# A change to a kernel

A Trainium2 kernel in raw Bass. Each change is traced through the code before it is run; then its result is given, and at the end why.

## The inputs

The reference program's inputs, by name, type and shape:

~~~text
x: float32 [4, 512, 256]
cond_1024: float32 [4, 256]
L0_cond_ln1_w: float32 [256]
L0_cond_ln1_b: float32 [256]
L0_cond_ln2_w: float32 [256]
L0_cond_ln2_b: float32 [256]
L0_cond_gamma_qkv: float32 [768]
L0_cond_gamma_attn_out: float32 [256]
L0_cond_w_qkv: float32 [256, 768]
L0_cond_b_qkv: float32 [768]
L0_cond_w_proj: float32 [256, 256]
L0_cond_b_proj: float32 [256]
L0_cond_w_fc1: float32 [256, 1024]
L0_cond_b_fc1: float32 [1024]
L0_cond_w_fc2: float32 [1024, 256]
L0_cond_b_fc2: float32 [256]
L0_cond_w_ada: float32 [256, 1536]
L0_cond_b_ada: float32 [1536]
L0_cond_gamma1: float32 [256]
L0_cond_gamma2: float32 [256]
~~~

## The kernel

This version passes the check below. Parts that the changes do not touch are left out, as marked.

~~~python
from contextlib import ExitStack
import concourse.bass as bass
from concourse import mybir
F32 = mybir.dt.float32
F32R = mybir.dt.float32r
I32 = mybir.dt.int32
ALU = mybir.AluOpType
ACT = mybir.ActivationFunctionType
AX = mybir.AxisListType
P = 128
B, N, C, H = 4, 512, 256, 16
D = C // H
MLP = 4 * C
KT = C // P
TT = N // P
NT = B * TT
G = 4
# ... lines 18 to 24 stand in the diff
GELU_SCALE = 0.7978845608028654
RSQRT_SEED = 1597463007.0
QROWS, MROWS = 3 * D, 2
# ... lines 28 to 31 left out
NCOLS = sum(n for _, n in COLS.values())
ROW_BV, ROW_GV, ROW_BP, ROW_B2 = range(4)
TROW_G1, TROW_GO, TROW_G2, TROW_AMSA, TROW_AMLP = range(5)
# ... lines 35 to 61 stand in the diff
    def count(*key):
        counts[key] = counts.get(key, 0) + 1
        return counts[key]
    def do(kind, *args):
        plan.append((kind, args))
    def fill(kind, *args, lo="pool", part=0, parts=1):
        if parts > 1:
            m = MATMULS[kind]
            do("part", kind, args, len(fills), m * part // parts, m * (part + 1) // parts)
            if part < parts - 1:
                return None
        eng = "act" if kind in ("turn1", "turn2", "qk", "maxrow", "fc1") else "dve"
        f = {"kind": kind, "args": args, "n": len(fills), "slot": len(fills) % RING,
             "eng": eng, "count": count("took", eng), "parted": parts > 1}
        if kind in ("turn1", "turn2", "qk"):
            f["split"] = count("split") - 1
            f["lo"], f["lo_count"] = lo, count("lo", lo)
        if kind == "fc1":
# ... lines 80 to 103 stand in the diff
    do("silu_wide")
    do("wq_lo")
    do("lo", fills[-1])
# ... lines 107 to 110 left out
    for t in range(TT):
        fill("v", 0, t)
    do("v_place", 0)
# ... lines 114 to 146 stand in the diff
            for t in range(TT):
                at(t0 + AHEAD["v"][t], "v", nb, t)
            for mt in range(2):
                for which in range(2):
                    at(t0 + AHEAD[f"qk{mt}"][which], "qk", nb, which, mt)
                at(t0 + AHEAD[f"qk_rows{mt}"][0], "qk_rows", nb, mt)
            at(t0 + AHEAD["residual1"][0], "residual1", nb)
# ... lines 154 to 199 stand in the diff
            position, _, kind, args = held.pop(0)
        else:
            timed.sort()
            position, _, kind, args = timed.pop(0)
        is_fill = kind in ("turn1", "turn2", "qk", "v", "proj", "fc1", "fc2", "max", "maxrow", "gate", "ada")
        if opened and is_fill:
            held.append((position, 0, kind, args))
# ... lines 207 to 219 stand in the diff
                at(position + k * FC2_EVERY, "more", kind, args, k)
        elif kind == "more":
            kind, args, k = args
            fill(kind, *args, part=k, parts=FC2_PARTS)
# ... lines 224 to 237 stand in the diff
def block_program(nc, x, cols, rows, trows, w_qkv, w_proj, w_fc1, w_fc2, w_ada, out):
    plan, fills = make_plan()
    def find(kind, *args):
        for f in fills:
            if f["kind"] == kind and f["args"] == args:
                return f
        raise KeyError((kind, args))
    with ExitStack() as ctx:
        def sb(name, shape, dt=F32):
            return ctx.enter_context(nc.sbuf_tensor(name, shape, dt))
        def sem(name):
            return ctx.enter_context(nc.semaphore(name))
# ... lines 250 to 254 left out
        QA = sb("QA", [P, H // 2, N], F32R)
        KA = sb("KA", [P, H // 2, N], F32R)
        QK = sb("QK", [P, 2, 2, N], F32R)
        PB = sb("PB", [P, 2, GH, N])
        VA = sb("VA", [P, TT, H, 2 * D])
        HT = sb("HT", [P, 2, KT, N], F32R)
        AH = sb("AH", [P, 2, KT, N], F32R)
        FULL = sb("FULL", [P, 2, N])
        NRM = sb("NRM", [P, TT, C])
        OS = sb("OS", [P, N])
        OC = sb("OC", [P, KT, N])
        LC = sb("LC", [P, KT, N])
# ... lines 267 to 274 left out
        VT = sb("VT", [P, TT, C])
# ... lines 276 to 283 stand in the diff
        adab1 = sb("adab1", [P, 12])
        silu = sb("silu", [P, 2 * B])
        tnh = sb("tnh", [P, 2 * B])
        LA = sb("LA", [P, 2, KT, B])
        LB = sb("LB", [P, 2, KT, B])
        lt = sb("lt", [P, KT, B])
        st6 = sb("st6", [P, TT, 6])
        mv = sb("mv", [P, TT, 2])
        ve = sb("ve", [P, TT])
        rs = sb("rs", [P, TT])
        rt = sb("rt", [P, TT])
        nmr = sb("nmr", [P, TT])
        with nc.sbuf_tensor("w_adaraw", [P, KT, 6 * C], F32) as w_adaraw, \
                nc.sbuf_tensor("silu_wide", [P, KT, B, P], F32) as silu_wide:
# ... lines 298 to 304 left out
        ST = [ctx.enter_context(nc.psum_tensor(f"ST{i}", [P, 2, N], F32)) for i in range(2)]
        SM = [ctx.enter_context(nc.psum_tensor(f"SM{i}", [P, N], F32)) for i in range(RING)]
        O = ctx.enter_context(nc.psum_tensor("O", [P, N], F32))
# ... lines 308 to 317 left out
        filled = sem("filled")
        rel = {"act": sem("act_took"), "dve": sem("dve_took")}
        stats_done, aggregated = sem("stats_done"), sem("aggregated")
        affine = sem("affine")
        seeded = sem("seeded")
        normed = {"pool": sem("pool_normed"), "dve": sem("dve_normed")}
        split = {"pool": sem("pool_split"), "dve": sem("dve_split")}
        qk_in = [sem("qk_in0"), sem("qk_in1")]
        mrow_in = [sem("mrow_in0"), sem("mrow_in1")]
        maxed = sem("maxed")
        v_biased, v_ready = sem("v_biased"), sem("v_ready")
        scored, exped, valued = sem("scored"), sem("exped"), sem("valued")
        o_copied, o_in = sem("o_copied"), sem("o_in")
        recip, attn_hi = sem("recip"), sem("attn_hi")
        attn_full = {"pool": sem("pool_attn_full"), "dve": sem("dve_attn_full")}
        attn_split = {"pool": sem("pool_attn_split"), "dve": sem("dve_attn_split")}
        gate_raw, gate_ready = sem("gate_raw"), sem("gate_ready")
        biased = sem("biased")
        x2_ready = sem("x2_ready")
        g_mid, g_tanh, g_full = map(sem, ("g_mid", "g_tanh", "g_full"))
        u_ready = {"pool": sem("pool_u_ready"), "dve": sem("dve_u_ready")}
# ... lines 339 to 344 stand in the diff
            if i == 0:
# ... lines 346 to 357 left out
        def write_gelu_lo(e, f):
            b, half, i = f["args"]
            u = [gelu_output(b, half)[:, k, 2 * i:2 * i + 2, :] for k in range(2)]
            e.wait_ge(g_full, f["gelu"] + 1)
            e.tensor_tensor(u[1], gelu_buffers(f)[1], u[0].bitcast(F32), ALU.subtract).then_inc(u_ready[f["ulo"]], 1)
# ... lines 363 to 370 stand in the diff
            e.tensor_tensor(OC[:, T, cs], OC[:, T, cs], LC[:, T, cs], ALU.mult).then_inc(attn_full[x["eng"]], 1)
        def divide_lo(e, x):
            T, cs = x["T"], slice(x["c"] * HALF, (x["c"] + 1) * HALF)
            e.wait_ge(attn_hi, x["n"] + 1)
# ... lines 375 to 400 stand in the diff
        def wait_division(e, sems, upto):
            for eng in sems:
# ... lines 403 to 409 stand in the diff
            for kind, a in plan:
# ... lines 411 to 430 left out
                if kind == "load_mlp":
                    sp.wait_ge(filled, find("ada", 1)["n"] + 1)
                    sp.wait_ge(filled, find("gate", B - 1, 1)["n"] + 1)
                    sp.dma_start(w_1raw[:, :, :], w_fc1.rearrange("(k p) n -> p k n", p=P)).then_inc(w1_in, 16)
                    sp.dma_start(w_2raw[:, :, :], w_fc2.rearrange("(k p) n -> p k n", p=P)).then_inc(w2_in, 16)
# ... lines 436 to 442 stand in the diff
                            for blk, hl in enumerate(parts):
                                sp.dma_start(
# ... lines 445 to 466 stand in the diff
                    sp.wait_ge(y_ready, k + 1)
                    sp.dma_start(out[b, t * P:(t + 1) * P, :], X[:, k, :]).then_inc(y_out, 16)
            sp.wait_ge(y_out, 16 * NT)
        @block.tensor
        def _(pe):
# ... lines 472 to 480 left out
            for kind, a in plan:
                if kind == "part" or kind == "fill" and not a[0]["parted"]:
# ... lines 483 to 501 left out
                    elif what == "gate":
# ... lines 503 to 506 left out
                        for k in range(KT):
# ... lines 508 to 518 stand in the diff
                        for k in range(KT):
                            wait_lo(pe, find("turn1", b, k))
# ... lines 521 to 523 left out
                    elif what == "v":
                        b, t = args
                        pe.wait_ge(wq_split, 1)
                        for k in range(KT):
                            wait_lo(pe, find("turn1", b, k))
# ... lines 529 to 556 stand in the diff
                            mm = products(ps[:, e * HALF:(e + 1) * HALF], lambda l, k: (w1_h, w1_l)[l][:, k, c0:c0 + P],
                                          lambda r, k: AH[:, r, k, half * HALF:(half + 1) * HALF],
                                          KT, 0, 3 * KT)
                    elif what == "fc2":
# ... lines 561 to 565 left out
                        mm = products(ps[:, 0:C], lambda l, k: u[:, l, k, c0:c0 + P],
                                      lambda r, k: (w2_h, w2_l)[r][:, k, :], FN, lo, hi)
                    if last_part:
# ... lines 569 to 602 stand in the diff
            for kind, a in plan:
                if kind == "setup":
                    act.wait_ge(cols_in, 16)
                    act.activation(tnh[:, :], col("cond", 0, 2 * B), ACT.Tanh, scale=0.5).then_inc(tanh_c, 1)
                    act.wait_ge(wq_in, 16)
                    act.activation(wqkv_h[:, :, :], w_qraw, ACT.Copy).then_inc(wq_hi, 1)
                if kind == "fill" and a[0]["eng"] == "act":
# ... lines 610 to 612 left out
                    if what in ("turn1", "turn2", "qk"):
                        if f["split"] >= 2:
                            wait_lo(act, next(x for x in fills if x.get("split") == f["split"] - 2))
                        if what == "qk":
# ... lines 617 to 619 left out
                            elif b >= 1:
                                act.wait_ge(qk_in[1], 16 * 12 * b)
# ... lines 622 to 643 stand in the diff
                        for x in reversed(fills[:f["n"]]):
# ... lines 645 to 651 stand in the diff
                                mm = act.activation(dst[:, e, :], ps[:, e * HALF:(e + 1) * HALF], func,
                                                    bias=col("fc1_b", 2 * i + e))
                        mm.then_inc(rel["act"], 1)
# ... lines 655 to 660 left out
                if kind == "scores":
# ... lines 662 to 665 left out
                    if s >= 2:
                        act.wait_ge(valued, s - 1)
                    act.activation(PB[:, s % 2, 2 * half:2 * half + 2, :], ST[half][:, :, :],
# ... lines 669 to 678 stand in the diff
                    raw, h, _l = weight_parts(i)
                    act.activation(h, raw, ACT.Copy).then_inc(w_hi, 1)
                if kind == "attn_hi":
                    x = a[0]
# ... lines 683 to 694 stand in the diff
                dve.wait_ge(dve_seq, done[0])
            def take(f):
                dve.wait_ge(filled, f["n"] + 1)
                return SM[f["slot"]]
            for kind, a in plan:
# ... lines 700 to 709 left out
                if kind == "fill" and a[0]["eng"] == "dve":
# ... lines 711 to 732 left out
                    elif what == "v":
# ... lines 734 to 736 left out
                        if b >= 1:
# ... lines 738 to 754 stand in the diff
                                ins = dve.tensor_copy(msv[:, :, half, 0, :], nmv[:, :, half, :])
                            link(ins)
# ... lines 757 to 759 left out
                            ins.then_inc(maxed, 1)
                    elif what == "proj":
                        b, t = args
# ... lines 763 to 783 stand in the diff
                if kind == "gelu_b":
                    f = a[0]
                    q = f["gelu"]
                    dve.wait_ge(rel["act"], f["count"])
# ... lines 788 to 820 left out
                if kind == "lo":
# ... lines 822 to 828 stand in the diff
                    if m == 0:
# ... lines 830 to 861 stand in the diff
                    divide(dve, a[0])
                if kind == "attn_lo" and a[0]["eng"] == "dve":
                    divide_lo(dve, a[0])
        @block.gpsimd
        def _(pool):
            seq = [0]
            def link(ins):
                seq[0] += 1
                ins.then_inc(pool_seq, 1)
                pool.wait_ge(pool_seq, seq[0])
            def lo(dst, full, hi):
                return pool.tensor_tensor(dst, full, hi.bitcast(F32), ALU.subtract)
            for kind, a in plan:
                if kind == "setup":
# ... lines 876 to 879 left out
                    pool.memset(MR[:, :].bitcast(F32), 1.0).then_inc(consts, 1)
                    pool.memset(VA[:, :, :, :], 1.0).then_inc(pool_seq, 1)
                    seq[0] += 1
# ... lines 883 to 899 stand in the diff
                    pool.wait_ge(w_hi, a[0] + 1)
                    raw, h, l = weight_parts(a[0])
                    lo(l, raw, h).then_inc(w_split, 1)
                if kind == "fill":
                    f = a[0]
                    what, args = f["kind"], f["args"]
# ... lines 906 to 912 stand in the diff
                            pool.wait_ge(trows_in, 16)
# ... lines 914 to 918 left out
                        pool.tensor_tensor(GATE[:, b, m, :], GATE[:, b, m, :], TR[:, TROW_G2 if m else TROW_G1, :],
                                           ALU.mult).then_inc(gate_ready, 1)
                if kind == "v_place":
# ... lines 922 to 928 stand in the diff
                                           VT[:, t, :].rearrange("p (h d) -> p h d", h=H),
                                           RW[:, ROW_GV, :].rearrange("p (h d) -> p h d", h=H),
                                           ALU.mult).then_inc(v_ready, 1)
# ... lines 932 to 968 left out
    ins = {k: nc.dram_tensor("in_" + k, v.shape, F32, kind="ExternalInput").ap() for k, v in arrays.items()}
# ... lines 970 to 973 left out
~~~

## The check

Each version is built for the chip and then run in the instruction-level simulator with its race detector on. The run must end, and the outputs must be finite and agree with the reference within bounds. A version can fail by a data race, a semaphore race, a deadlock, NaN or inf, wrong values, a read of memory that it has not written, or a refusal by the build. The simulator fills memory that was never written with NaN and refuses most reads of bytes that still belong to an earlier tile. The race detector takes semaphore waits and drains, with what follows from them, as order. Queue order serves between TensorE's matmuls and transposes, except in the row-tile case below; on another engine it does not order a compute instruction's write after an earlier compute instruction's read, whatever the distance. It also counts as data races, when nothing orders them, two engines on one PSUM bank and 32-partition quadrant, reads included; two matmuls from different row tiles of one tiling mode into one bank and quadrant; and two Pool instructions in which different Q7 cores both read or both write the same 16 partitions, the cores being counted from each operand's start partition. A wait on an engine's compute instruction covers its earlier compute instructions. Most reads of SBUF or PSUM bytes last written under another tensor's name are refused, padding included.

## Change 1, to the kernel above

~~~diff
--- before.py
+++ after.py
@@ -18,7 +18,8 @@
 GH = H // G
 FN = MLP // P
 HALF = N // 2
-STEPS = B * G * TT
+HB = 2 * B
+STEPS = HB * G * 2
 RING = 3
 EPS = 1e-6
 GELU_CUBIC = 0.044715
@@ -35,27 +36,26 @@
 SH_MSA, SC_MSA, G_MSA, SH_MLP, SC_MLP, G_MLP = range(6)
 MATMULS = {"qk": 3 * KT, "v": 3 * KT, "proj": 3 * KT, "fc1": 6 * KT, "fc2": 3 * FN}
 AHEAD = {
-    "turn1": (0.1, 0.5), "v": (1.1, 1.6, 2.1, 2.6), "qk0": (4.2, 4.7), "qk1": (15.1, 15.6),
-    "residual1": (3.9,), "qk_rows0": (7.99,), "qk_rows1": (16.9,)}
-STATS1, LN1 = (11.2, 11.4, 11.6, 11.8), 11.9
+    "turn1": (0.1, 0.5), "v": (1.1, 1.6, 2.1, 2.6), "qk0": (4.2, 4.7), "qk1": (14.3, 14.8),
+    "residual1": (12.5,), "qk_rows0": (12.4,), "qk_rows1": (15.9,)}
+STATS1, LN1 = (12.1, 12.3, 12.5, 12.7), 12.9
 BEHIND = {
-    "proj": (3.1, 3.35, 3.6, 3.85), "stats": (3.2, 3.45, 3.7, 3.95), "ln2": (4.0,),
-    "turn2": (5.4, 5.8), "residual2": (7.0,),
-    "fc1": (6.3, 7.1, 7.6, 8.3, 10.7, 11.1, 11.6, 12.3), "fc2": (9.4, 10.2, 13.6, 14.5)}
-GELU = (0.35, 0.7, 1.0)
-FC2_PARTS, FC2_EVERY = 3, 0.3
-RECIP = ((12.3, 12.8), (17.2, 17.7))
-DIVIDE = ((12.9, 13.4), (17.5, 18.0))
-ATTN_HI = ((13.3, 13.8), (17.9, 18.4))
-ATTN_LO = ((13.5, 14.0), (18.0, 18.5))
-GATES = (0.7, 1.2, 1.7, 2.3, 3.1, 3.7, 4.2, 5.2)
-ADA1, RESIDUAL_0, LOAD_MLP = 5.7, 8.0, 8.5
-WEIGHTS = (6.9, 11.9, 12.9, 13.9, 14.9)
-TAIL = {"proj": (3.0, 3.1, 3.2, 3.3), "ln2": (3.5,), "turn2": (4.0, 4.1), "residual2": (4.5,),
-        "fc1": (5.0, 5.5, 6.0, 7.0, 8.0, 9.0, 10.0, 11.0), "fc2": (9.9, 10.9, 14.0, 14.1)}
-TAIL_GELU = (0.6, 0.9, 1.2)
-MAXES, MAXROW = 3.0, 3.3
-TAIL_DVE_LO = tuple((B - 1) * FN + i for i in range(0, FN, 2))
+    "recip": (-2.5, 1.0), "divide": (-1.9, 1.3), "attn_hi": (-1.5, 1.6), "attn_lo": (-1.4, 1.7),
+    "proj": (2.2, 2.5), "stats": (2.3, 2.6), "ln2": (2.8,), "turn2": (3.7,), "residual2": (4.2,),
+    "fc1": (4.2, 4.7, 5.2, 5.7), "fc2": (7.0, 7.8)}
+GELU = (0.35, 0.5, 0.9)
+TAIL = {
+    "recip": (-2.5, 1.0), "divide": (-1.9, 1.1), "attn_hi": (-1.5, 1.2), "attn_lo": (-1.4, 1.3),
+    "proj": (2.2, 2.5), "stats": (2.3, 2.6), "ln2": (2.8,), "turn2": (3.7,), "residual2": (4.2,),
+    "fc1": (4.2, 4.7, 5.2, 5.7), "fc2": (7.0, 7.8)}
+TAIL_GELU = (0.35, 0.7, 1.1)
+FC2_PARTS, FC2_EVERY = 3, 0.06
+GATES = (0.7, 1.1, 1.5, 1.9, 2.4, 2.9, 3.4, 3.9)
+ADA1, RESIDUAL_0, LOAD_MLP = 4.4, 6.0, 4.8
+WEIGHTS = (5.0, 7.5, 8.5, 9.5, 10.5)
+SCORES1, VALUES = 0.33, 0.67
+MAX_START, MAXES, MAXROW = -0.7, 2.0, 1.36
+TAIL_DVE_LO = tuple(HB * FN // 2 - i for i in (4, 2))
 def make_plan():
     plan, fills = [], []
     counts = {}
@@ -80,24 +80,25 @@
             f["gelu"] = count("gelu") - 1
             f["ulo"] = "dve" if f["gelu"] in TAIL_DVE_LO else "pool"
             f["ulo_count"] = count("ulo", f["ulo"])
-            f["buffer"] = f["gelu"] % 2 if args[0] < B - 1 else 2 + f["gelu"] % 4
+            f["buffer"] = f["gelu"] % 2 if args[:2] < (B - 1, 1) else 2 + f["gelu"] % 4
         fills.append(f)
         plan.append(("fill", (f,)))
         return f
     def maxes(n):
-        b, g = divmod(n, G)
-        return [("max", b, g, j, t) for t in range(TT) for j in range(GH)]
-    def stats(m, b):
-        for t in range(TT):
+        return [("max", n, j, t) for t in range(2) for j in range(GH)]
+    def stats(m, b, tiles):
+        for t in tiles:
             do("stats", m, b, t)
-    def norm_tokens(m, b, eng="pool"):
-        do("ln", {"m": m, "b": b, "n": count("ln") - 1, "eng": eng, "count": count("ln", eng)})
-    def division(b, T, c, eng="pool"):
+    def norm_tokens(m, b, tiles, eng="pool"):
+        do("ln", {"m": m, "b": b, "tiles": tiles, "n": count("ln") - 1, "eng": eng,
+                  "count": count("ln", eng), "stats": counts.get("stats", 0) + len(tiles)})
+        counts["stats"] = counts.get("stats", 0) + len(tiles)
+    def division(b, c, T, eng="pool"):
         return {"b": b, "T": T, "c": c, "eng": eng, "count": count("division", eng),
                 "n": count("division") - 1}
     do("setup")
-    stats(0, 0)
-    norm_tokens(0, 0, "dve")
+    stats(0, 0, range(TT))
+    norm_tokens(0, 0, range(TT), "dve")
     fill("ada", 0)
     fill("turn1", 0, 0)
     fill("turn1", 0, 1, lo="dve")
@@ -114,33 +115,31 @@
     fill("qk", 0, 0, 1)
     fill("qk", 0, 1, 1)
     do("qk_rows", 0, 1)
-    stats(0, 1)
-    norm_tokens(0, 1)
+    stats(0, 1, range(TT))
+    norm_tokens(0, 1, range(TT))
     gates = [("gate", b, m) for b in range(B) for m in range(2)]
     for m in maxes(0):
         fill(*m)
-    fill("maxrow", 0, 0)
+    fill("maxrow", 0)
     timed = []
     def at(position, kind, *args):
-        timed.append((position, len(timed), kind, args))
+        timed.append((position, count("timed"), kind, args))
     for s in range(STEPS):
-        b, i = divmod(s, G * TT)
-        n, kt = divmod(s, TT)
+        n, kp = divmod(s, 2)
         at(s, "scores", s, 0)
-        at(s + 1 / 3, "scores", s, 1)
+        at(s + SCORES1, "scores", s, 1)
         if s >= 1:
-            at(s + 2 / 3, "values", s - 1)
-        if i == 0 and b >= 1:
-            at(s + 2 / 3, "v_place", b)
-        if kt == 0 and s >= 1:
-            at(s + 2 / 3, "attn_out", n - 1)
-        if kt == 0 and n + 1 < B * G:
+            at(s + VALUES, "values", s - 1)
+        if s % (4 * G) == 0 and s >= 1:
+            at(s + VALUES, "v_place", s // (4 * G))
+        if kp == 0 and s >= 1:
+            at(s + VALUES, "attn_out", n - 1)
+        if kp == 0 and n + 1 < HB * G:
             for k, m in enumerate(maxes(n + 1)):
-                at(s + (k + 0.5) * MAXES / (GH * TT), *m)
-            at(s + MAXROW, "maxrow", *divmod(n + 1, G))
+                at(s + MAX_START + (k + 0.5) * MAXES / (2 * GH), *m)
+            at(s + MAXROW, "maxrow", n + 1)
     for b in range(B):
-        t0 = b * G * TT
-        nb, pb = b + 1, b - 1
+        t0, nb = b * 4 * G, b + 1
         if nb < B:
             for k in range(KT):
                 at(t0 + AHEAD["turn1"][k], "turn1", nb, k)
@@ -154,46 +153,33 @@
         if nb + 1 < B:
             for t in range(TT):
                 at(t0 + STATS1[t], "stats", 0, nb + 1, t)
-            at(t0 + LN1, "norm_tokens", 0, nb + 1)
-        if b == 0:
-            for k, g in enumerate(gates):
-                at(GATES[k], *g)
-            at(ADA1, "ada", 1)
-            at(RESIDUAL_0, "residual1", 0)
-            at(LOAD_MLP, "load_mlp")
-            for k in range(5):
-                at(WEIGHTS[k], "weights", k)
-        for T in range(2):
-            for c in range(2):
-                if (b, T) < (B - 1, 1):
-                    at(t0 + RECIP[T][c], "recip", b, T, c)
-                    at(t0 + DIVIDE[T][c], "divide", b, T, c)
-        if pb >= 0:
-            for t in range(TT):
-                at(t0 + BEHIND["proj"][t], "proj", pb, t)
-                at(t0 + BEHIND["stats"][t], "stats", 1, pb, t)
-                at(t0 + BEHIND["fc2"][t], "fc2", pb, t)
-            at(t0 + BEHIND["ln2"][0], "norm_tokens", 1, pb)
-            for k in range(KT):
-                at(t0 + BEHIND["turn2"][k], "turn2", pb, k)
-            at(t0 + BEHIND["residual2"][0], "residual2", pb)
-            for k in range(FN):
-                at(t0 + BEHIND["fc1"][k], "fc1", pb, k // 4, k % 4)
-    last = B - 1
-    for position, kind, *args in (
-            (0.0, "values", STEPS - 1), (0.1, "attn_out", B * G - 1),
-            (1.0, "recip", last, 1, 0), (1.1, "divide", last, 1, 0), (1.3, "recip", last, 1, 1),
-            (1.7, "divide", last, 1, 1), (TAIL["ln2"][0], "norm_tokens", 1, last, "dve"),
-            (TAIL["residual2"][0], "residual2", last)):
-        at(STEPS + position, kind, *args)
-    for t in range(TT):
-        at(STEPS + TAIL["proj"][t], "proj", last, t)
-        at(STEPS + TAIL["proj"][t] + 0.01, "stats", 1, last, t)
-        at(STEPS + TAIL["fc2"][t], "fc2", last, t)
-    for k in range(KT):
-        at(STEPS + TAIL["turn2"][k], "turn2", last, k)
-    for k in range(FN):
-        at(STEPS + TAIL["fc1"][k], "fc1", last, k // 4, k % 4)
+            at(t0 + LN1, "norm_tokens", 0, nb + 1, range(TT))
+    for k, g in enumerate(gates):
+        at(GATES[k], *g)
+    at(ADA1, "ada", 1)
+    at(RESIDUAL_0, "residual1", 0)
+    at(LOAD_MLP, "load_mlp")
+    for k in range(5):
+        at(WEIGHTS[k], "weights", k)
+    at(STEPS, "values", STEPS - 1)
+    at(STEPS + 0.1, "attn_out", HB * G - 1)
+    last = (B - 1, 1)
+    for b in range(B):
+        for c in range(2):
+            t0, when = (2 * b + c + 1) * 2 * G, TAIL if (b, c) == last else BEHIND
+            tiles = range(2 * c, 2 * c + 2)
+            for T in range(2):
+                at(t0 + when["recip"][T], "recip", b, c, T)
+                at(t0 + when["divide"][T], "divide", b, c, T)
+            for k, t in enumerate(tiles):
+                at(t0 + when["proj"][k], "proj", b, t)
+                at(t0 + when["stats"][k], "stats", 1, b, t)
+                at(t0 + when["fc2"][k], "fc2", b, t)
+            at(t0 + when["ln2"][0], "norm_tokens", 1, b, tiles, "dve" if (b, c) == last else "pool")
+            at(t0 + when["turn2"][0], "turn2", b, c)
+            at(t0 + when["residual2"][0], "residual2", b, c)
+            for k in range(FN // 2):
+                at(t0 + when["fc1"][k], "fc1", b, c, k)
     opened, held = None, []
     while timed or held:
         if held and not opened:
@@ -207,13 +193,13 @@
         elif kind == "norm_tokens":
             norm_tokens(*args)
         elif kind == "divide":
-            b, T, c = args
-            tail = (b, T) == (last, 1)
-            x = division(*args, eng="dve" if tail else "pool")
+            b, c, T = args
+            when = TAIL if (b, c) == last else BEHIND
+            x = division(*args, eng="dve" if (b, c, T) == (*last, 1) else "pool")
             do("divide", x)
-            at(position + 0.3 if tail else b * G * TT + ATTN_HI[T][c], "attn_hi", x)
-            at(position + 0.5 if tail else b * G * TT + ATTN_LO[T][c], "attn_lo", x)
-        elif kind == "fc2" and FC2_PARTS > 1 and args[0] < last:
+            at(position + when["attn_hi"][T] - when["divide"][T], "attn_hi", x)
+            at(position + when["attn_lo"][T] - when["divide"][T], "attn_lo", x)
+        elif kind == "fc2" and FC2_PARTS > 1 and (args[0], args[1] // 2) != last:
             opened = args
             fill(kind, *args, part=0, parts=FC2_PARTS)
             for k in range(1, FC2_PARTS):
@@ -224,14 +210,15 @@
             if k == FC2_PARTS - 1:
                 opened = None
         elif is_fill:
-            tail_lo = "dve" if (kind, args) == ("turn2", (last, 1)) else "pool"
+            tail_lo = "dve" if (kind, args) == ("turn2", last) else "pool"
             f = fill(kind, *args, lo=tail_lo)
             if tail_lo == "dve":
                 at(position + 0.1, "lo", f)
             if kind == "fc1":
+                after = TAIL_GELU if args[:2] == last else GELU
                 for k, name in enumerate(("gelu_b", "gelu_c", "gelu_d")):
-                    at(position + (TAIL_GELU if args[0] == last else GELU)[k], name, f)
-                at(position + (TAIL_GELU if args[0] == last else GELU)[2] + 0.02, "gelu_lo", f)
+                    at(position + after[k], name, f)
+                at(position + after[2] + 0.02, "gelu_lo", f)
         else:
             do(kind, *args)
     return plan, fills
@@ -276,8 +263,8 @@
         PT = sb("PT", [P, C])
         ident = sb("ident", [P, P])
         MR = sb("MR", [2 * GH, N], F32R)
-        nm = sb("nm", [P, TT, GH])
-        ms = sb("ms", [P, TT, 2 * GH], F32R)
+        nm = sb("nm", [P, 2, GH])
+        ms = sb("ms", [P, 2, 2 * GH], F32R)
         PC = sb("PC", [P, NCOLS])
         qkb = sb("qkb", [P, 4])
         qkg = sb("qkg", [P, 4])
@@ -339,6 +326,10 @@
         y_ready, y_out = sem("y_ready"), sem("y_out")
         def col(name, i, n=1):
             return PC[:, COLS[name][0] + i:COLS[name][0] + i + n]
+        def group(n):
+            return n // (2 * G), n // G % 2, n % G
+        def tokens(c):
+            return slice(c * HALF, (c + 1) * HALF)
         def half_rows(h):
             return 64 * (h % 2)
         def weight_parts(i):
@@ -363,8 +354,12 @@
         def split_tile(f):
             if f["kind"] == "qk":
                 return [QK[:, f["args"][1], i, :] for i in range(2)]
-            t = HT if f["kind"] == "turn1" else AH
-            return [t[:, i, f["args"][1], :] for i in range(2)]
+            if f["kind"] == "turn2":
+                return [AH[:, i, :, f["args"][1] * HALF:(f["args"][1] + 1) * HALF] for i in range(2)]
+            return [HT[:, i, f["args"][1], :] for i in range(2)]
+        def full_tile(f):
+            t = FULL[:, f["split"] % 2, :]
+            return t.rearrange("p (k n) -> p k n", k=KT) if f["kind"] == "turn2" else t
         def divide(e, x):
             T, cs = x["T"], slice(x["c"] * HALF, (x["c"] + 1) * HALF)
             e.wait_ge(recip, x["n"] + 1)
@@ -375,26 +370,28 @@
             e.wait_ge(attn_full[x["eng"]], x["count"])
             e.tensor_tensor(AH[:, 1, T, cs], OC[:, T, cs], AH[:, 0, T, cs].bitcast(F32),
                             ALU.subtract).then_inc(attn_split[x["eng"]], 1)
-        def newton(e, link):
+        def newton(e, link, x):
+            ts = slice(x["tiles"][0], x["tiles"][-1] + 1)
             for _ in range(3):
-                link(e.tensor_tensor(rt[:, :], rs[:, :], rs[:, :], ALU.mult))
-                link(e.tensor_tensor(rt[:, :], rt[:, :], ve[:, :], ALU.mult))
-                link(e.tensor_scalar(rt[:, :], rt[:, :], -0.5, 1.5, ALU.mult, ALU.add))
-                link(e.tensor_tensor(rs[:, :], rs[:, :], rt[:, :], ALU.mult))
-            link(e.tensor_tensor(nmr[:, :], mv[:, :, 0], rs[:, :], ALU.mult))
-            link(e.tensor_scalar(nmr[:, :], nmr[:, :], -1.0, 0.0, ALU.mult, ALU.add))
+                link(e.tensor_tensor(rt[:, ts], rs[:, ts], rs[:, ts], ALU.mult))
+                link(e.tensor_tensor(rt[:, ts], rt[:, ts], ve[:, ts], ALU.mult))
+                link(e.tensor_scalar(rt[:, ts], rt[:, ts], -0.5, 1.5, ALU.mult, ALU.add))
+                link(e.tensor_tensor(rs[:, ts], rs[:, ts], rt[:, ts], ALU.mult))
+            link(e.tensor_tensor(nmr[:, ts], mv[:, ts, 0], rs[:, ts], ALU.mult))
+            link(e.tensor_scalar(nmr[:, ts], nmr[:, ts], -1.0, 0.0, ALU.mult, ALU.add))
         def write_normed(e, x):
             if x["n"] >= 1:
                 old = norms[x["n"] - 1]
-                e.wait_ge(filled, find(f"turn{old['m'] + 1}", old["b"], KT - 1)["n"] + 1)
-            for t in range(TT):
+                turned = ("turn2", old["b"], old["tiles"][0] // 2) if old["m"] else ("turn1", old["b"], KT - 1)
+                e.wait_ge(filled, find(*turned)["n"] + 1)
+            for t in x["tiles"]:
                 ins = e.tensor_scalar(NRM[:, t, :], X[:, x["b"] * TT + t, :], rs[:, t:t + 1], nmr[:, t:t + 1],
                                       ALU.mult, ALU.add)
             ins.then_inc(normed[x["eng"]], 1)
         norms = [a[0] for k, a in plan if k == "ln"]
         divisions = [a[0] for k, a in plan if k == "divide"]
-        def wait_normed(e, m, b):
-            x = next(x for x in norms if (x["m"], x["b"]) == (m, b))
+        def wait_normed(e, m, b, t):
+            x = next(x for x in norms if (x["m"], x["b"]) == (m, b) and t in x["tiles"])
             e.wait_ge(normed[x["eng"]], x["count"])
         def wait_lo(e, f):
             e.wait_ge(split[f["lo"]], f["lo_count"])
@@ -403,7 +400,7 @@
                 done = [x["count"] for x in divisions[:upto] if x["eng"] == eng]
                 if done:
                     e.wait_ge(sems[eng], done[-1])
-        res_order = [(k, a[0]) for k, a in plan if k in ("residual1", "residual2")]
+        res_order = [(k, *a) for k, a in plan if k in ("residual1", "residual2")]
         block = ctx.enter_context(nc.Block())
         @block.sync
         def _(sp):
@@ -436,7 +433,7 @@
                 if kind == "qk_rows":
                     b, mt = a
                     if b >= 1:
-                        sp.wait_ge(scored, 2 * ((b - 1) * G * TT + (8 if mt == 0 else 16)))
+                        sp.wait_ge(scored, 2 * ((b - 1) * 4 * G + (12 if mt == 0 else 16)))
                     for dst, which, parts in ((QA, 0, (0, 0, 1)), (KA, 1, (0, 1, 0))):
                         wait_lo(sp, find("qk", b, which, mt))
                         for half in range(2):
@@ -445,22 +442,23 @@
                                     dst[64 * half + D * blk:64 * half + D * (blk + 1), 4 * mt:4 * mt + 4, :].bitcast(F32),
                                     QK[64 * half:64 * half + 64, which, hl, :].bitcast(F32)).then_inc(qk_in[mt], 16)
                 if kind == "fill" and a[0]["kind"] == "maxrow":
-                    b, g = a[0]["args"]
+                    n = a[0]["args"][0]
+                    b, c, g = group(n)
                     sp.wait_ge(rel["act"], a[0]["count"])
                     for half in range(2):
-                        sp.dma_start(QA[64 * half + QROWS:64 * half + QROWS + MROWS, 2 * g:2 * g + 2, :].bitcast(F32),
-                                     MR[4 * half:4 * half + 4, :].bitcast(F32)).then_inc(mrow_in[g % 2], 16)
+                        sp.dma_start(QA[64 * half + QROWS:64 * half + QROWS + MROWS, 2 * g:2 * g + 2, tokens(c)].bitcast(F32),
+                                     MR[4 * half:4 * half + 4, tokens(n % 2)].bitcast(F32)).then_inc(mrow_in[n % 2], 16)
                 if kind == "attn_out":
                     n = a[0]
-                    b, g = divmod(n, G)
+                    b, c, g = group(n)
                     sp.wait_ge(o_copied, n + 1)
                     if g in (0, 2) and b >= 1:
-                        last_use = (b - 1) * 4 + (4 if g else 2)
+                        last_use = 2 * (2 * (b - 1) + c) + g // 2 + 1
                         wait_division(sp, attn_split, last_use)
                         wait_division(sp, attn_full, last_use)
                     part = slice(64 * (g % 2), 64 * (g % 2) + 64)
-                    sp.dma_start(OC[part, g // 2, :], OS[0:P:2, :]).then_inc(o_in, 16)
-                    sp.dma_start(LC[part, g // 2, :], OS[1:P:2, :]).then_inc(o_in, 16)
+                    sp.dma_start(OC[part, g // 2, tokens(c)], OS[0:P:2, tokens(n % 2)]).then_inc(o_in, 16)
+                    sp.dma_start(LC[part, g // 2, tokens(c)], OS[1:P:2, tokens(n % 2)]).then_inc(o_in, 16)
                 if kind == "fill" and a[0]["kind"] == "fc2":
                     b, t = a[0]["args"]
                     k = b * TT + t
@@ -508,11 +506,14 @@
                             mm = pe.matmul(ps[:, 0:C], silu_wide[:, k, b, :], w_adaraw[:, k, c0:c0 + C],
                                            start=(k == 0), stop=(k == KT - 1))
                     elif what in ("turn1", "turn2"):
-                        b, k = args
                         pe.wait_ge(consts, 2)
-                        wait_normed(pe, int(what[-1]) - 1, b)
-                        for t in range(TT):
-                            mm = pe.transpose(ps[:, t * P:(t + 1) * P], NRM[:, t, k * P:(k + 1) * P], ident[:, :])
+                        if what == "turn1":
+                            parts = [(t, args[1]) for t in range(TT)]
+                        else:
+                            parts = [(2 * args[1] + t, k) for k in range(KT) for t in range(2)]
+                        wait_normed(pe, int(what[-1]) - 1, args[0], parts[0][0])
+                        for at, (t, k) in enumerate(parts):
+                            mm = pe.transpose(ps[:, at * P:(at + 1) * P], NRM[:, t, k * P:(k + 1) * P], ident[:, :])
                     elif what == "qk":
                         b, which, mt = args
                         pe.wait_ge(wq_split, 1)
@@ -529,28 +530,27 @@
                         mm = products(ps[:, 0:C], lambda l, k: HT[:, l, k, t * P:(t + 1) * P],
                                       lambda r, k: (wqkv_h, wqkv_l)[r][:, k, 2 * C:3 * C], KT, lo, hi)
                     elif what == "max":
-                        b, g, j, t = args
+                        n, j, t = args
+                        b, c, g = group(n)
                         h = g * GH + j
-                        if (g % 2, j, t) == (0, 0, 0):
+                        if c == 0 and (g % 2, j, t) == (0, 0, 0):
                             pe.wait_ge(qk_in[g // 2], 16 * 12 * (b + 1))
-                        r = half_rows(h)
-                        mm = pe.matmul(ps[:, :], QA[r:r + QROWS, h // 2, t * P:(t + 1) * P],
+                        r, q0 = half_rows(h), (2 * c + t) * P
+                        mm = pe.matmul(ps[:, :], QA[r:r + QROWS, h // 2, q0:q0 + P],
                                        KA[r:r + QROWS, h // 2, :], start=True, stop=True)
                     elif what == "maxrow":
-                        b, g = args
-                        pe.wait_ge(maxed, b * G + g + 1)
-                        for t in range(TT):
+                        pe.wait_ge(maxed, args[0] + 1)
+                        for t in range(2):
                             mm = pe.transpose(ps[0:2 * GH, t * P:(t + 1) * P], ms[:, t, :].bitcast(F32), ident[:, :])
                     elif what == "proj":
                         b, t = args
-                        wait_division(pe, attn_split, 4 * b + 3 + t // 2)
+                        wait_division(pe, attn_split, 2 * (2 * b + t // 2) + 2)
                         pe.wait_ge(w_split, 1)
                         mm = products(ps[:, 0:C], lambda l, k: AH[:, l, k, t * P:(t + 1) * P],
                                       lambda r, k: (wp_h, wp_l)[r][:, k, :], KT, lo, hi)
                     elif what == "fc1":
                         b, half, i = args
-                        for k in range(KT):
-                            wait_lo(pe, find("turn2", b, k))
+                        wait_lo(pe, find("turn2", b, half))
                         pe.wait_ge(w_split, 3)
                         for e in range(lo // (3 * KT), hi // (3 * KT)):
                             c0 = (2 * i + e) * P
@@ -569,34 +569,38 @@
                         mm.then_inc(filled, 1)
                 if kind == "scores":
                     s, half = a
-                    b, i = divmod(s, G * TT)
-                    g, kt = divmod(i, TT)
-                    n = s // TT
+                    n, kp = divmod(s, 2)
+                    b, c, g = group(n)
                     if s >= 1:
                         pe.wait_ge(exped, 2 * (s - 1) + half + 1)
-                    if kt == 0 and half == 0:
-                        pe.wait_ge(mrow_in[g % 2], 32 * (n // 2 + 1))
+                    if kp == 0 and half == 0:
+                        pe.wait_ge(mrow_in[n % 2], 32 * (n // 2 + 1))
                         if n == 0:
                             pe.wait_ge(ones_in, 32)
                     for e in range(2):
                         h = g * GH + 2 * half + e
                         r = half_rows(h)
-                        mm = pe.matmul(ST[half][:, e, :], KA[r:r + QROWS + MROWS, h // 2, kt * P:(kt + 1) * P],
-                                       QA[r:r + QROWS + MROWS, h // 2, :], start=True, stop=True)
+                        for kt in range(2):
+                            k0 = (2 * kp + kt) * P
+                            mm = pe.matmul(ST[half][:, e, kt * HALF:(kt + 1) * HALF],
+                                           KA[r:r + QROWS + MROWS, h // 2, k0:k0 + P],
+                                           QA[r:r + QROWS + MROWS, h // 2, tokens(c)], start=True, stop=True)
                     mm.then_inc(scored, 1)
                 if kind == "values":
                     s = a[0]
-                    b, i = divmod(s, G * TT)
-                    g, kt = divmod(i, TT)
-                    n = s // TT
+                    n, kp = divmod(s, 2)
+                    b, c, g = group(n)
                     pe.wait_ge(exped, 2 * s + 2)
-                    if i == 0:
+                    if s % (4 * G) == 0:
                         pe.wait_ge(v_ready, TT * (b + 1))
-                    if kt == 0 and n >= 1:
-                        pe.wait_ge(o_copied, n)
-                    for j in range(GH):
-                        mm = pe.matmul(O[2 * D * j:2 * D * (j + 1), :], VA[:, kt, g * GH + j, :],
-                                       PB[:, s % 2, j, :], start=(kt == 0), stop=(kt == TT - 1))
+                    if kp == 0 and n >= 2:
+                        pe.wait_ge(o_copied, n - 1)
+                    for kt in range(2):
+                        for j in range(GH):
+                            mm = pe.matmul(O[2 * D * j:2 * D * (j + 1), tokens(n % 2)],
+                                           VA[:, 2 * kp + kt, g * GH + j, :],
+                                           PB[:, s % 2, j, kt * HALF:(kt + 1) * HALF],
+                                           start=(kp == 0 and kt == 0), stop=(kp == 1 and kt == 1))
                     mm.then_inc(valued, 1)
         @block.scalar
         def _(act):
@@ -622,22 +626,29 @@
                             act.wait_ge(silu_ready, 1)
                             i = 2 * which + mt
                             dst, bias, scale = QK[:, which, 0, :], qkb[:, i:i + 1], qkg[:, i:i + 1]
+                        elif what == "turn1":
+                            b, k = args
+                            act.wait_ge(affine, 1)
+                            dst = HT[:, 0, k, :]
+                            bias, scale = LB[:, 0, k, b:b + 1], LA[:, 0, k, b:b + 1]
+                        if what != "turn2":
+                            act.activation(full_tile(f), ps[:, :], ACT.Identity, bias=bias, scale=scale)
+                            act.activation(dst, ps[:, :], ACT.Identity, bias=bias, scale=scale).then_inc(rel["act"], 1)
                         else:
-                            b, k = args
-                            m = int(what[-1]) - 1
-                            act.wait_ge(affine, m + 1)
-                            dst = (HT, AH)[m][:, 0, k, :]
-                            bias, scale = LB[:, m, k, b:b + 1], LA[:, m, k, b:b + 1]
-                        act.activation(FULL[:, f["split"] % 2, :], ps[:, :], ACT.Identity, bias=bias, scale=scale)
-                        act.activation(dst, ps[:, :], ACT.Identity, bias=bias, scale=scale).then_inc(rel["act"], 1)
+                            b, c = args
+                            act.wait_ge(affine, 2)
+                            for dst in (full_tile(f), AH[:, 0, :, tokens(c)]):
+                                for k in range(KT):
+                                    ins = act.activation(dst[:, k, :], ps[:, tokens(k)], ACT.Identity,
+                                                         bias=LB[:, 1, k, b:b + 1], scale=LA[:, 1, k, b:b + 1])
+                            ins.then_inc(rel["act"], 1)
                     elif what == "maxrow":
-                        b, g = args
-                        n = b * G + g
-                        if n >= 1:
-                            act.wait_ge(mrow_in[(g - 1) % 2], 32 * ((n - 1) // 2 + 1))
+                        n = args[0]
+                        if n >= 2:
+                            act.wait_ge(mrow_in[n % 2], 32 * (n // 2))
                         else:
                             act.wait_ge(ones_in, 32)
-                        act.activation(MR[:, :], ps[0:2 * GH, :], ACT.Copy).then_inc(rel["act"], 1)
+                        act.activation(MR[:, tokens(n % 2)], ps[0:2 * GH, 0:HALF], ACT.Copy).then_inc(rel["act"], 1)
                     elif what == "fc1":
                         b, half, i = args
                         q = f["gelu"]
@@ -645,7 +656,7 @@
                             if x.get("buffer") == f["buffer"]:
                                 wait_gelu(act, x)
                                 break
-                        if b == B - 1:
+                        if f["buffer"] >= 2:
                             act.wait_ge(valued, STEPS)
                         for func, dst in zip((ACT.Identity, ACT.Square), gelu_buffers(f)):
                             for e in range(2):
@@ -669,10 +680,10 @@
                                    ACT.Exp).then_inc(exped, 1)
                 if kind == "attn_out":
                     n = a[0]
-                    act.wait_ge(valued, TT * (n + 1))
-                    if n >= 1:
-                        act.wait_ge(o_in, 32 * n)
-                    act.activation(OS[:, :], O[:, :], ACT.Copy).then_inc(o_copied, 1)
+                    act.wait_ge(valued, 2 * (n + 1))
+                    if n >= 2:
+                        act.wait_ge(o_in, 32 * (n - 1))
+                    act.activation(OS[:, tokens(n % 2)], O[:, tokens(n % 2)], ACT.Copy).then_inc(o_copied, 1)
                 if kind == "weights":
                     i = a[0]
                     act.wait_ge((wp_in, w1_in, w1_in, w2_in, w2_in)[i], 16)
@@ -683,12 +694,13 @@
                     b, T, cs = x["b"], x["T"], slice(x["c"] * HALF, (x["c"] + 1) * HALF)
                     act.wait_ge(attn_full[x["eng"]], x["count"])
                     if b >= 1:
-                        act.wait_ge(filled, find("fc1", b - 1, 1, 3)["n"] + 1)
+                        act.wait_ge(filled, find("fc1", b - 1, x["c"], 3)["n"] + 1)
                     act.activation(AH[:, 0, T, cs], OC[:, T, cs], ACT.Copy).then_inc(attn_hi, 1)
         @block.vector
         def _(dve):
             done = [0]
             seen_aggr = [0]
+            pt_used = None
             def link(ins):
                 done[0] += 1
                 ins.then_inc(dve_seq, 1)
@@ -738,17 +750,16 @@
                             dve.wait_ge(v_ready, TT * b)
                         dve.tensor_tensor(VT[:, t, :], ps[:, 0:C], RW[:, ROW_BV, :], ALU.add).then_inc(rel["dve"], 1)
                     elif what == "max":
-                        b, g, j, t = args
-                        n = b * G + g
+                        n, j, t = args
                         if (j, t) == (0, 0) and n >= 1:
                             dve.wait_ge(maxed, n)
                         pos = 2 * (j % 2) + j // 2
                         dve.tensor_reduce(nm[:, t, pos:pos + 1], ps[:, :], AX.X, ALU.max,
                                           negate=True).then_inc(rel["dve"], 1)
-                        if (j, t) == (GH - 1, TT - 1):
+                        if (j, t) == (GH - 1, 1):
                             dve.wait_ge(rel["dve"], f["count"])
                             if n >= 1:
-                                dve.wait_ge(filled, find("maxrow", *divmod(n - 1, G))["n"] + 1)
+                                dve.wait_ge(filled, find("maxrow", n - 1)["n"] + 1)
                             nmv = nm[:, :, :].rearrange("p t (a l) -> p t a l", a=2)
                             msv = ms[:, :, :].rearrange("p t (a s l) -> p t a s l", a=2, s=2)
                             for half in range(2):
@@ -763,21 +774,18 @@
                         dve.wait_ge(gate_ready, 2 * B)
                         dve.wait_ge(biased, res_order.index(("residual1", b)) + 1)
                         xt = X[:, b * TT + t, :]
-                        if t >= 1:
-                            dve.wait_ge(x2_ready, b * TT + t)
-                        elif b >= 1:
-                            dve.wait_ge(y_ready, b * TT)
+                        if pt_used:
+                            dve.wait_ge(*pt_used)
+                        pt_used = (x2_ready, b * TT + t + 1)
                         dve.tensor_tensor(PT[:, :], ps[:, 0:C], GATE[:, b, 0, :], ALU.mult).then_inc(rel["dve"], 1)
                         dve.wait_ge(rel["dve"], f["count"])
                         dve.tensor_tensor(xt, PT[:, :], xt, ALU.add).then_inc(x2_ready, 1)
                     elif what == "fc2":
                         b, t = args
                         k = b * TT + t
-                        dve.wait_ge(biased, res_order.index(("residual2", b)) + 1)
-                        if t == 0:
-                            dve.wait_ge(x2_ready, (b + 1) * TT)
-                        else:
-                            dve.wait_ge(y_ready, k)
+                        dve.wait_ge(biased, res_order.index(("residual2", b, t // 2)) + 1)
+                        dve.wait_ge(*pt_used)
+                        pt_used = (y_ready, k + 1)
                         dve.tensor_tensor(PT[:, :], ps[:, 0:C], GATE[:, b, 1, :], ALU.mult).then_inc(rel["dve"], 1)
                         dve.wait_ge(rel["dve"], f["count"])
                         dve.tensor_tensor(X[:, k, :], PT[:, :], X[:, k, :], ALU.add).then_inc(y_ready, 1)
@@ -822,7 +830,7 @@
                     f = a[0]
                     dve.wait_ge(rel["act"], f["count"])
                     h, l = split_tile(f)
-                    dve.tensor_tensor(l, FULL[:, f["split"] % 2, :], h.bitcast(F32),
+                    dve.tensor_tensor(l, full_tile(f), h.bitcast(F32),
                                       ALU.subtract).then_inc(split["dve"], 1)
                 if kind == "stats":
                     m, b, t = a
@@ -830,32 +838,33 @@
                         dve.wait_ge(x_in[b], 16)
                     else:
                         dve.wait_ge(x2_ready, TT * b + t + 1)
-                    if t == 0 and (m, b) != (0, 0):
+                    if seen_aggr[0]:
                         dve.wait_ge(aggregated, seen_aggr[0])
                     dve.bn_stats(st6[:, t, :], X[:, b * TT + t, :]).then_inc(stats_done, 1)
                 if kind == "ln":
                     x = a[0]
-                    dve.wait_ge(stats_done, TT * (x["n"] + 1))
+                    dve.wait_ge(stats_done, x["stats"])
+                    ts = slice(x["tiles"][0], x["tiles"][-1] + 1)
                     for e in range(x["n"]):
                         if e == x["n"] - 1:
                             dve.wait_ge(normed[norms[e]["eng"]], norms[e]["count"])
-                    for t in range(TT):
+                    for t in x["tiles"]:
                         ins = dve.bn_aggr(mv[:, t, :], st6[:, t, :])
                     ins.then_inc(aggregated, 1)
                     seen_aggr[0] += 1
                     dve.wait_ge(aggregated, seen_aggr[0])
-                    link(dve.tensor_scalar(ve[:, :], mv[:, :, 1], EPS, None, ALU.add))
-                    ins = dve.tensor_scalar(rs[:, :].bitcast(I32), ve[:, :].bitcast(I32), -0.5, RSQRT_SEED,
+                    link(dve.tensor_scalar(ve[:, ts], mv[:, ts, 1], EPS, None, ALU.add))
+                    ins = dve.tensor_scalar(rs[:, ts].bitcast(I32), ve[:, ts].bitcast(I32), -0.5, RSQRT_SEED,
                                             ALU.mult, ALU.add)
                     if x["eng"] == "pool":
                         ins.then_inc(seeded, 1)
                     else:
                         link(ins)
-                        newton(dve, link)
+                        newton(dve, link, x)
                         write_normed(dve, x)
                 if kind == "recip":
-                    b, T, c = a
-                    dve.wait_ge(o_in, 32 * (G * b + 2 * T + 2))
+                    b, c, T = a
+                    dve.wait_ge(o_in, 32 * (G * (2 * b + c) + 2 * T + 2))
                     cs = slice(c * HALF, (c + 1) * HALF)
                     dve.reciprocal(LC[:, T, cs], LC[:, T, cs]).then_inc(recip, 1)
                 if kind == "divide" and a[0]["eng"] == "dve":
@@ -883,17 +892,18 @@
                     pool.wait_ge(pool_seq, seq[0])
                 if kind == "ln" and a[0]["eng"] == "pool":
                     pool.wait_ge(seeded, a[0]["count"])
-                    newton(pool, link)
+                    newton(pool, link, a[0])
                     write_normed(pool, a[0])
                 if kind == "residual1" or kind == "residual2":
                     b, m = a[0], int(kind[-1]) - 1
-                    wait_normed(pool, m, b)
+                    tiles = range(2 * a[1], 2 * a[1] + 2) if m else range(TT)
+                    wait_normed(pool, m, b, tiles[0])
                     pool.wait_ge(gate_ready, 2 * b + m + 1)
-                    at = res_order.index((kind, b))
+                    at = res_order.index((kind, *a))
                     if at >= 1:
                         pool.wait_ge(biased, at)
                     link(pool.tensor_tensor(GB[:, :], GATE[:, b, m, :], RW[:, ROW_B2 if m else ROW_BP, :], ALU.mult))
-                    for t in range(TT):
+                    for t in tiles:
                         ins = pool.tensor_tensor(X[:, b * TT + t, :], X[:, b * TT + t, :], GB[:, :], ALU.add)
                     ins.then_inc(biased, 1)
                 if kind == "weights":
@@ -906,7 +916,7 @@
                     if f.get("lo") == "pool":
                         pool.wait_ge(rel["act"], f["count"])
                         h, l = split_tile(f)
-                        lo(l, FULL[:, f["split"] % 2, :], h).then_inc(split["pool"], 1)
+                        lo(l, full_tile(f), h).then_inc(split["pool"], 1)
                     if what == "gate":
                         b, m = args
                         if (b, m) == (0, 0):
@@ -922,7 +932,7 @@
                     b = a[0]
                     pool.wait_ge(rows_in, 16)
                     if b >= 1:
-                        pool.wait_ge(valued, G * TT * b)
+                        pool.wait_ge(valued, 4 * G * b)
                     for t in range(TT):
                         pool.wait_ge(rel["dve"], find("v", b, t)["count"])
                         pool.tensor_tensor(VA[:, t, :, 0:2 * D:2],
~~~

### Trace

1. The diff, hunk by hunk.
- Constants: `HB = 8`, `STEPS = HB * G * 2 = 64`. A step is one query half, four heads, two key tiles; new positions.
- `make_plan`: `max` and `maxrow` keyed by group n in 0..31; `ln` carries `tiles` and `stats`; divisions, fc1 and turn2 go by half c; gelu buffers 2..5 serve the last half only.
- `nm`, `ms`: shrunk to two tiles.
- Helpers: `group`, `tokens`, `full_tile`; `newton` and `write_normed` by tile.
- SP: maxrow and attn_out DMAs move 256 columns; `mrow_in[n % 2]`.
- PE: turn2 fills one half of both k; scores put two 256-column products in a bank; values write `O[..., tokens(n % 2)]`, with a later `o_copied` wait.
- ACT: turn2 split, maxrow and attn_out on alternating halves of `MR`, `OS`, `O`.
- DVE: `pt_used`, partial stats, recip order.
- Pool: `newton` by tile, residual by half, v_place count `4 * G * b`.

2. Plan arithmetic. `group(n)` gives b = n//8, c = n//4%2, g = n%4: n=0 is (0,0,0), n=13 is (1,1,1), n=31 is (3,1,3). `TAIL_DVE_LO` = 32-4 and 32-2 = 28, 30; the last half's four gelus number 28..31, and `2 + gelu % 4` gives buffers 2..5. `maxes(1)` begins at -0.7+0.125 = -0.575; sorting accepts it. Closed.

3. LayerNorm counts. Does `stats_done >= x["stats"]` match? The first ln has 4, the second 8; then the two tiles of (1,0,0) at 10.3 and 10.5 with ln at 10.8 give 10; the four at 12.1..12.7 with ln at 12.9 give 14. The groups do not interleave, so the totals match. `dve.wait_ge(aggregated, seen_aggr[0])` now precedes every later bn_stats, so `st6` reuse is ordered. The next ln waits for the previous `normed` before touching `mv`, `rs`, `ve`. Closed.

4. turn2 and AH. `for at, (t, k) in enumerate(parts)` places k=0 at columns 0..255 and k=1 at 256..511; ACT reads `ps[:, tokens(k)]` and writes `AH[:, 0, :, tokens(c)]`. `full_tile` has the same (k n) layout, and the lo pass reads that view. fc1 waits `find("turn2", b, half)`, whose one fill covers both k. attn_hi for b>=1 waits the earlier image's `fc1 (b-1, c, 3)`, the last reader of that half. Closed.

5. Scores banks. `ST[half][:, e, kt*HALF:...]` is 256 fp32 = 1 KiB inside bank e. Both kt products of a bank have the same r = 64*(h%2), so one row tile writes each bank. `start=True` on the second kt clears bits, not the finished first result. Reuse waits `exped >= 2*(s-1)+half+1`. Closed.

6. maxrow. For n=2, ACT waits `mrow_in[0] >= 32`: the two DMAs of n=0. The DMA of n=2 follows that ACT write, so no third increment is in flight on that semaphore. `MR[:, tokens(n % 2)]` is [8,256], matching the source `ps[0:2 * GH, 0:HALF]`. Closed.

7. `O` is [P, N] fp32: 2 KiB, one bank. PE writes quadrants j=0..3, columns `tokens(n % 2)`; ACT copies all 128 partitions of one half. Question: when PE starts group n's half, can ACT still be reading group n-1's half of the same bank?
- PE: `if kp == 0 and n >= 2: pe.wait_ge(o_copied, n - 1)`. That covers the copy of n-2 only; for n=1 no such wait is issued.
- ACT: `act.wait_ge(valued, 2 * (n + 1))`, then `act.activation(OS[:, tokens(n % 2)], O[:, tokens(n % 2)], ...)`.

8. First trip, n=1. attn_out(0) is planned at s=2, position 2.67, right after values(1). values(2), the first write of `O` columns 256..511, is at 3.67 and waits `exped >= 6`. The sixth exp is exp(2,1), planned at 2.33, so it stands before attn_out(0) in ACT's program. A wait on it covers instructions before it, not the copy after it. Later ACT exps begin with exp(3,0), exped 7, which PE first awaits at scores(4,0), position 4.0, after values(2).

9. Could another PE wait between 2.67 and 3.67 cover the copy? The fills there are max(2) with its last at 3.175, a gate at 2.9, maxrow(2) at 3.36, a gate at 3.4 and max(3) at 3.425. With `RING = 3`, the one at 3.425 needs the release of 3.175, a DVE one. The next max, at 3.675, would be the first to need ACT's maxrow(2), and it stands after values(2). maxrow(2) waits `maxed >= 3`; its printed DVE inputs are max tiles and the older maxrow fill. The qk fills begin at 4.2. scores(3,*) wait `exped` 5 and 6. None reaches o_copied 1. The body of a gate fill is partly left out, but its printed chain uses setup weights and `silu_wide`.

10. Thus values(2) on PE and the ACT read for attn_out(0) have no order. Their bytes are disjoint, but the Trainium skill's PSUM page says any two engines on one bank and 32-partition quadrant collide, disjoint columns included. The check counts exactly that. The old count waited `o_copied, n` before the next group touched the bank. The finding follows: a PSUM bank conflict.

11. Middle and last. At n=16, values(32) waits `o_copied >= 15`, and the copy of 15 is number 16; the direct wait has the same gap. At n=31, values(62) waits 30 while copy 30 is number 31. Other fills may sometimes cover a trip, but the first is open.

12. `o_in`. attn_out(2) waits `o_in >= 32*(2-1) = 32` to reuse OS half 0. By then SP may have issued DMAs of n=0 and n=1, since o_copied 2 needs no `o_in` wait at n=1. Four transfers of 16 then feed one semaphore. The skill's DMA page warns of mixed counts for two DMAs in flight sharing a semaphore. Whether a second fault, a semaphore race, follows here is left open. Its earliest plan positions, 5.5 and 6.67, come after 3.67.

13. PT and projection. `pt_used` holds the last consumer's semaphore and count, in DVE program order; the biased count is indexed by (kind, b, c). For proj (b,t), `2*(2*b+t//2)+2` selects both T divisions of its half. SP's `last_use` for b=1, c=0, g=0 is 1, the division of (0,0,T=0). Closed.

14. Ranking: the O bank is met first, at values(2) against attn_out(0), and is unordered by the printed program on every schedule. The `o_in` question comes later in the plan. No cycle, illegal operand or unwritten read was found. The forecast is a data race of the PSUM bank kind.

Verdict before the run: it fails with a data race (chance of passing: 5 in 100).

### Result

The version failed with a data race.

~~~text
PsumBankConflict: PSUM bank conflict (core 0): PE WRITE(O) and the earlier Activation READ(O) both use PSUM bank 7, partitions 0-31, and nothing orders them: the earlier instruction is Activation instruction #27 and engine PE is only synchronized with Activation instructions through #26.
Prior Instruction I-4174 : ACT Activation wait:S[valued]>=2 out=[dt.float32@OS_set:[[512, 128], [1, 256]]] in=[dt.float32@O_set:[[512, 128], [1, 256]], 0, 1, 0] func=ActivationFunctionType.Copy  update:S[o_copied]++1
Current Instruction I-755 :  PE Matmult wait:S[exped]>=6 out=[dt.float32@O_set+256:[[512, 32], [1, 256]]] in=[dt.float32@PB_set:[[4096, 128], [1, 256]], dt.float32@VA_set+128:[[2048, 128], [1, 32]]] start_tensor_calc=True stop_tensor_calc=False tile_size=(128, 32) tile_position=(0, 0) 
~~~

## Trying a fix

Steps 7 to 10 name it: Activation instruction #27, with `valued>=2`, is the copy for attn_out(0), and the PE Matmult with `exped>=6` at `O_set+256` is values(2). values must again wait `o_copied, n`. Step 12's `o_in` doubt is met by ordering each group's DMAs on SP.

~~~diff
--- before.py
+++ after.py
@@ -453,4 +453,6 @@
                     b, c, g = group(n)
                     sp.wait_ge(o_copied, n + 1)
+                    if n >= 1:
+                        sp.wait_ge(o_in, 32 * n)
                     if g in (0, 2) and b >= 1:
                         last_use = 2 * (2 * (b - 1) + c) + g // 2 + 1
@@ -594,6 +596,6 @@
                     if s % (4 * G) == 0:
                         pe.wait_ge(v_ready, TT * (b + 1))
-                    if kp == 0 and n >= 2:
-                        pe.wait_ge(o_copied, n - 1)
+                    if kp == 0 and n >= 1:
+                        pe.wait_ge(o_copied, n)
                     for kt in range(2):
                         for j in range(GH):
~~~

At n=1, values(2) now follows copy 0, planned one position earlier, so no cycle arises. The SP wait orders group n's increments after all 32*n earlier ones, while both OS halves remain in use. SP waits only on its own issued DMAs. The remaining risk is a race in the reworked plan, hidden until now, or in left-out lines. Chance of passing: 76 in 100.

The patched version passed the check.

The pass confirms that the restored PE wait cures the bank conflict; the patched version was not run on a chip. It gives up the double buffering of `O`: a group's first `values` no longer overlaps the previous group's copy. The SP wait gives up the overlap of successive groups' output DMAs and holds later SP work behind them. No printed run tested that hunk alone, so no run proves that the check needs it.

## Why change 1 failed

The deciding rule goes by bank and quadrant, whatever the columns: the check enforces it, and the Trainium skill's PSUM page states it. `tokens(n % 2)` splits `O` by columns only, so its halves are not separate buffers. Before the change, `o_copied, n` with `n >= 1` protected the whole bank. A run on a chip could go wrong too: by that page an overlap raises `PSUM_COLLISION` and mostly corrupts the read.

The trace in hindsight. The forecast was right about the data race, and steps 7 to 10 decided it. Step 9 leans partly on left-out gate lines, and the result settles that doubt.

Step 3 says "10.3 and 10.5"; `BEHIND` gives 8+2.3 and 8+2.6, so 10.3 and 10.6, with the totals unchanged. Step 13 says "indexed by (kind, b, c)"; residual1 entries are (kind, b).

Step 12's possible second fault, a semaphore race, is borne out by no run: the failing run stopped at the bank conflict. In the failing version no printed line orders group 1's increments after group 0's or after ACT's wait. In the patched version SP waits `o_in, 32 * n` before it issues group n's DMAs, so their increments come after the counted ones.

To carry over. When a change double-buffers halves of a single PSUM bank and relaxes the reuse wait by one group, check the order between any two engines' accesses, reads and writes alike, by bank and quadrant, not by columns.
